# A change to a kernel

A Trainium2 kernel in raw Bass. Each change is traced through the code before it is run; then its result is given, and at the end why.

## The inputs

From the reference program:

~~~python
kernel_name = 'mk_dlrm_tower_d1_rec_r8_b9d384'
~~~

The reference program's inputs, by name, type and shape:

~~~text
dense_ctx: float32 [2048, 16]
ids: int32 [2048, 32]
tbl_0: float32 [1250, 256]
tbl_1: float32 [12500, 256]
tbl_2: float32 [1000, 256]
tbl_3: float32 [1250, 256]
tbl_4: float32 [1000, 256]
tbl_5: float32 [1000, 256]
tbl_6: float32 [1000, 256]
tbl_7: float32 [1250, 256]
tbl_8: float32 [1000, 256]
tbl_9: float32 [1000, 256]
tbl_10: float32 [1250, 256]
tbl_11: float32 [1250, 256]
tbl_12: float32 [12500, 256]
tbl_13: float32 [12500, 256]
tbl_14: float32 [1000, 256]
tbl_15: float32 [12500, 256]
tbl_16: float32 [12500, 256]
tbl_17: float32 [1250, 256]
tbl_18: float32 [1000, 256]
tbl_19: float32 [12500, 256]
tbl_20: float32 [1250, 256]
tbl_21: float32 [12500, 256]
tbl_22: float32 [12500, 256]
tbl_23: float32 [1250, 256]
tbl_24: float32 [1000, 256]
tbl_25: float32 [1250, 256]
tbl_26: float32 [1000, 256]
tbl_27: float32 [1000, 256]
tbl_28: float32 [1250, 256]
tbl_29: float32 [1000, 256]
tbl_30: float32 [1000, 256]
tbl_31: float32 [1250, 256]
W_top1: float32 [512, 512]
b_top1: float32 [512]
W_top2: float32 [512, 256]
b_top2: float32 [256]
W_top3: float32 [256, 1]
~~~

## The kernel

This version passes the check below.

~~~python
from contextlib import ExitStack
import numpy as np
import concourse.bass as bass
import concourse.mybir as mybir
FIELDS = 32
D = 256
P = 128
BATCH = 2048
CONTEXT = 16
HALF = FIELDS // 2
PAIRS = FIELDS * (FIELDS - 1) // 2
CYCLIC = FIELDS * (HALF - 1)
HIDDEN1 = 512
HIDDEN2 = 256
SMALL_ROWS = 1000
EVEN_FIELDS = [2, 4, 5]
ODD_FIELDS = [6, 8, 9]
SMALL_FIELDS = EVEN_FIELDS + ODD_FIELDS
SMALL = len(SMALL_FIELDS)
SLOTS = SMALL_FIELDS + [f for f in range(FIELDS) if f not in SMALL_FIELDS]
TILES = BATCH // P
def pair_order():
    upper = np.zeros((FIELDS, FIELDS), np.int64)
    rows, cols = np.triu_indices(FIELDS, k=1)
    upper[rows, cols] = upper[cols, rows] = np.arange(PAIRS)
    upper = upper[np.ix_(SLOTS, SLOTS)]
    order = [upper[i, (i + k) % FIELDS] for i in range(FIELDS) for k in range(1, HALF)]
    order += [upper[i, i + HALF] for i in range(HALF)]
    order += list(range(PAIRS, PAIRS + CONTEXT))
    return np.array(order)
def dlrm_tower(nc, dense_ctx, ids, small_ids, tables, w1, b1, w2, b2, w3, out):
    fp32 = mybir.dt.float32
    fp32r = mybir.dt.float32r
    int32 = mybir.dt.int32
    ALU = mybir.AluOpType
    ACT = mybir.ActivationFunctionType
    CHUNKS = D // P
    QUADS = P // FIELDS
    GROUPS = P // QUADS
    FEATURES = PAIRS + CONTEXT
    COLS = FIELDS - 1
    KC = FEATURES // P
    M1 = HIDDEN1 // P
    ZROW = FIELDS + HALF
    SUB = 8
    SP = SMALL_ROWS // SUB
    SP_WIDE = SP // 16 * 16
    EVENS = len(EVEN_FIELDS)
    PAIRED = [list(range(f, min(f + 2, FIELDS))) for f in range(SMALL, FIELDS, 2)]
    ODD_PAIRED = [list(range(f, min(f + 2, SMALL))) for f in range(EVENS, SMALL, 2)]
    UNITS = [(0, unit) for unit in PAIRED + ODD_PAIRED]
    BEGIN = [0, len(UNITS)]
    for later in range(1, TILES):
        UNITS += [(later, unit) for unit in PAIRED]
        BEGIN.append(len(UNITS))
    PLACES = 9
    ACT_UNITS = [0, 1, 2, 6, 8, 10, 12]
    RING = 4
    LOOK_AFTER = [2, 5, 8, 11]
    SPLIT_AFTER = [0, 2, 5, 8]
    EARLY_AFTER = [3, 4, 5, 6]
    TURN_FEATURES_AFTER = 6
    LAYER1_AFTER = [0, 1, 2, 3]
    LAYER2_AFTER = 6
    LAST_LAYER1_AFTER = [7, 8, 9, 10]
    LAST_LAYER2_AFTER = 11
    PARTS = 8
    GPP = GROUPS // PARTS
    BANK_GROUPS = GROUPS // 2
    HALVES = 2
    WIDE = 2 * COLS
    LAST_BANKS = 4
    LAST_GROUPS = GROUPS // LAST_BANKS
    AT_ONCE = 2
    STEPS = SUB // AT_ONCE
    IDS_RING = 3
    OUTS = 4 * CHUNKS
    LOOKUPS, FIRST = [], {}
    for step in range(-1, TILES):
        FIRST[step] = len(LOOKUPS)
        n = step + 1
        if step == -1:
            LOOKUPS += [(f, 0, 2) for f in range(EVENS)] + [(EVENS, 1, 2)]
        elif n < TILES and n % 2 == 0:
            LOOKUPS += [(f, n, 2) for f in range(EVENS)]
        elif n < TILES:
            LOOKUPS += [(f, n, min(2, TILES - n)) for f in range(EVENS + (n == 1), SMALL)]
    FIRST[TILES] = len(LOOKUPS)
    PRODUCTS = CHUNKS * SUB * 2
    ctx = ExitStack()
    with ctx:
        def sbuf(name, shape, dt=fp32):
            return ctx.enter_context(nc.sbuf_tensor(name, shape, dt))
        def psum(name, shape):
            return ctx.enter_context(nc.psum_tensor(name, shape, fp32))
        def sem(name):
            return ctx.enter_context(nc.semaphore(name))
        row_ids = sbuf("row_ids", [P, TILES, FIELDS], int32)
        ids_across = sbuf("ids_across", [P, IDS_RING, 2 * P], int32)
        row_numbers = sbuf("row_numbers", [SP, SUB], int32)
        sub_row = sbuf("sub_row", [SP, SUB])
        one_hot = [sbuf(f"one_hot{i}", [SP, SUB, 2 * P], fp32r) for i in range(2)]
        with nc.sbuf_tensor("landed", [SP, SMALL, SUB, 2, D], fp32) as landed:
            pass
        small = sbuf("small", [SP, SMALL, SUB, 2, D], fp32r)
        rows = sbuf("rows", [P, PLACES, 2, D])
        turned = sbuf("turned", [P, CHUNKS, P, FIELDS])
        ahead = sbuf("ahead", [P, SMALL, CHUNKS, 2 * P])
        products = sbuf("products", [P, COLS * (ZROW + 1)])
        area = sbuf("area", [P, SUB * D])
        w1_sb = sbuf("w1_sb", [P, KC, HIDDEN1])
        w2_sb = sbuf("w2_sb", [P, M1, HIDDEN2])
        w3_sb = sbuf("w3_sb", [P, HIDDEN2])
        b1_sb = sbuf("b1_sb", [P, M1])
        b2_sb = sbuf("b2_sb", [P, HIDDEN2])
        ident = sbuf("ident", [P, P])
        y_sb = sbuf("y_sb", [P, TILES])
        quad_ps = psum("quad_ps", [P, LAST_BANKS, 512])
        gram_ps = quad_ps[:, 0:2, :]
        turn_ps = [psum(f"turn_ps{i}", [P, 512]) for i in range(RING - 2)] + [quad_ps[:, b, :] for b in (2, 3)]
        look_ps = psum("look_ps", [P, 512])
        top_ps = psum("top_ps", [P, KC * P])
        features = area[:, 0:FEATURES]
        features_t = area[:, FEATURES:2 * FEATURES].rearrange("p (k s) -> p k s", k=KC)
        hidden1 = area[:, 2 * FEATURES:3 * FEATURES].rearrange("p (m s) -> p m s", m=M1)
        last_h1 = [top_ps, look_ps, turn_ps[0], turn_ps[1]]
        last_h2 = turn_ps[2]
        spare_ps = turn_ps[0]
        weighted = area[:, 3 * FEATURES:3 * FEATURES + HIDDEN2]
        y_rows = area[0:TILES, 0:P]
        high_ps = [bank[0:SP, 0:AT_ONCE * D].rearrange("p (r d) -> p r d", r=AT_ONCE)
                   for bank in (gram_ps[:, 1, :], top_ps)]
        square = products[:, 0:COLS * ZROW].rearrange("p (i j) -> p i j", j=ZROW)
        diagonal = products[:, :].rearrange("p (i k) -> p i k", k=ZROW + 1)
        row_ids_in = [sem(f"row_ids_in{i}") for i in range(2)]
        ids_across_in = [sem(f"ids_across_in{i}") for i in range(IDS_RING)]
        dense_in = sem("dense_in")
        weights_in = sem("weights_in")
        table_in = [sem(f"table_in{i}") for i in range(SMALL)]
        gathered = [sem(f"gathered{i}") for i in range(PLACES)]
        row_numbers_ready = sem("row_numbers_ready")
        ident_zero = sem("ident_zero")
        ident_ready = sem("ident_ready")
        sub_row_ready = sem("sub_row_ready")
        high_copied = sem("high_copied")
        low_parts = sem("low_parts")
        high_ready = sem("high_ready")
        one_hot_made = sem("one_hot_made")
        looked_up = sem("looked_up")
        look_kept = sem("look_kept")
        placed = sem("placed")
        turn_done = sem("turn_done")
        act_kept = sem("act_kept")
        dve_kept = sem("dve_kept")
        gram_done = sem("gram_done")
        last_gram_done = sem("last_gram_done")
        act_aligned = sem("act_aligned")
        dve_aligned = sem("dve_aligned")
        unfolded = sem("unfolded")
        last_wrapped = sem("last_wrapped")
        dve_picked = sem("dve_picked")
        wrapped = sem("wrapped")
        picked = sem("picked")
        ft_done = sem("ft_done")
        ft_kept = sem("ft_kept")
        h1_done = sem("h1_done")
        last_h1_done = sem("last_h1_done")
        h1_kept = sem("h1_kept")
        h2_done = sem("h2_done")
        h2_kept = sem("h2_kept")
        y_done = sem("y_done")
        y_turned = sem("y_turned")
        y_kept = sem("y_kept")
        y_out = sem("y_out")
        PICKS = 3
        LOADED = KC + 4
        def by_act(n):
            return n - BEGIN[UNITS[n][0]] in ACT_UNITS
        def n_act_kept(n):
            return sum(by_act(m) for m in range(n + 1))
        def n_dve_kept(n):
            return sum(not by_act(m) for m in range(n + 1))
        def n_gathered(n):
            return 16 * sum(len(UNITS[m][1]) for m in range(n % PLACES, n + 1, PLACES))
        def n_ids(n):
            return 16 * (n // IDS_RING + 1)
        block = ctx.enter_context(nc.Block())
        @block.sync
        def _(sp):
            def load_ids(n):
                f, t, tiles = LOOKUPS[n]
                if n >= IDS_RING:
                    sp.wait_ge(one_hot_made, n - IDS_RING + 1)
                sp.dma_start(ids_across[:, n % IDS_RING, 0:tiles * P],
                             small_ids[f, t * P:(t + tiles) * P].partition_broadcast(P),
                             ).then_inc(ids_across_in[n % IDS_RING], 16)
            def load_table(i):
                table = tables[i].rearrange("(p r) d -> p r d", r=SUB)
                sp.dma_start(landed[0:SP_WIDE, i, :, 1, :], table[0:SP_WIDE, :, :]).then_inc(table_in[i], 16)
                sp.dma_start(landed[SP_WIDE:SP, i, :, 1, :], table[SP_WIDE:SP, :, :]).then_inc(table_in[i], 16)
            def load_dense(t):
                if t > 0:
                    sp.wait_ge(ft_done, t)
                sp.dma_start(features[:, PAIRS:FEATURES], dense_ctx[t * P:(t + 1) * P, :]).then_inc(dense_in, 16)
            sp.dma_start(row_ids[:, 0, :], ids[:, 0, :]).then_inc(row_ids_in[0], 16)
            load_ids(0)
            load_table(0)
            load_ids(1)
            load_ids(2)
            load_table(1)
            sp.dma_start(row_ids[:, 1:TILES, :], ids[:, 1:TILES, :]).then_inc(row_ids_in[1], 16)
            load_ids(3)
            load_ids(4)
            for i in range(2, SMALL):
                load_table(i)
            load_dense(0)
            sp.dma_start(w2_sb[:, :, :], w2.rearrange("(k p) n -> p k n", p=P)).then_inc(weights_in, 16)
            sp.dma_start(w3_sb[:, :], w3.rearrange("n a -> (a n)").partition_broadcast(P)).then_inc(weights_in, 16)
            sp.dma_start(b1_sb[:, :], b1).then_inc(weights_in, 16)
            sp.dma_start(b2_sb[:, :], b2.partition_broadcast(P)).then_inc(weights_in, 16)
            for c in range(KC):
                sp.dma_start(w1_sb[:, c, :], w1[c * P:(c + 1) * P, :]).then_inc(weights_in, 16)
            load_ids(5)
            for t in range(TILES):
                if t + 2 in FIRST:
                    for n in range(FIRST[t + 1], FIRST[t + 2]):
                        load_ids(n)
                if t + 1 < TILES:
                    load_dense(t + 1)
            sp.wait_ge(y_kept, 1)
            sp.dma_start(out.rearrange("(t p) a -> t (p a)", p=P), y_rows).then_inc(y_out, 16)
            sp.wait_ge(y_out, 16)
        @block.gpsimd
        def _(pool):
            def gather(n):
                t, unit = UNITS[n]
                if n == 0 or n == BEGIN[1]:
                    pool.wait_ge(row_ids_in[t], 16)
                if n >= PLACES:
                    pool.wait_ge(turn_done, n - PLACES + 1)
                for j, f in enumerate(unit):
                    pool.indirect_dma_start(
                        out=rows[:, n % PLACES, j, :], out_offset=None, in_=tables[f],
                        in_offset=bass.IndirectOffsetOnAxis(ap=row_ids[:, t, f:f + 1], axis=0),
                    ).then_inc(gathered[n % PLACES], 16)
            pool.memset(ident[:, :], 0.0).then_inc(ident_zero, 1)
            pool.wait_ge(ident_zero, 1)
            pool.affine_select(out=ident[:, :], in_=ident[:, :], compare_op=ALU.not_equal, fill=1.0,
                               base=0, pattern=[[-1, P]], channel_multiplier=1).then_inc(ident_ready, 1)
            pool.iota(row_numbers[:, :], pattern=[[1, SUB]], base=0,
                      channel_multiplier=SUB).then_inc(row_numbers_ready, 1)
            for n in range(len(UNITS)):
                gather(n)
        @block.tensor
        def _(pe):
            def turn(n):
                _, unit = UNITS[n]
                pe.wait_ge(gathered[n % PLACES], n_gathered(n))
                if n >= RING:
                    if by_act(n - RING):
                        pe.wait_ge(act_kept, n_act_kept(n - RING))
                    else:
                        pe.wait_ge(dve_kept, n_dve_kept(n - RING))
                for c in range(CHUNKS):
                    for j in range(len(unit)):
                        at = (c * len(unit) + j) * P
                        last = pe.transpose(turn_ps[n % RING][:, at:at + P],
                                            rows[:, n % PLACES, j, c * P:(c + 1) * P], ident[:, :])
                last.then_inc(turn_done, 1)
            def look_up(n, first, end):
                f, _, tiles = LOOKUPS[n]
                width = tiles * P
                if first == 0:
                    pe.wait_ge(one_hot_made, n + 1)
                    if n < SMALL:
                        pe.wait_ge(low_parts, (f + 1) * STEPS)
                    if n > 0:
                        pe.wait_ge(look_kept, n)
                for k in range(first, end):
                    c, r, part = k // (2 * SUB), k // 2 % SUB, k % 2
                    last = pe.matmul(look_ps[:, c * width:(c + 1) * width],
                                     small[:, f, r, part, c * P:(c + 1) * P], one_hot[n % 2][:, r, 0:width],
                                     start=(r == 0 and part == 0), stop=(r == SUB - 1 and part == 1))
                if end == PRODUCTS:
                    last.then_inc(looked_up, 1)
            def gram(t, portion):
                if portion == 0:
                    pe.wait_ge(act_kept, n_act_kept(BEGIN[t + 1] - 1))
                    pe.wait_ge(dve_kept, n_dve_kept(BEGIN[t + 1] - 1))
                    pe.wait_ge(placed, 2 * t + 1)
                    if t > 0:
                        pe.wait_ge(unfolded, t)
                if t == 0 and portion == PARTS // 2:
                    pe.wait_ge(low_parts, SMALL * STEPS)
                for g in range(portion * GPP, (portion + 1) * GPP):
                    at = g % BANK_GROUPS * COLS
                    for c in range(CHUNKS):
                        for q in range(QUADS):
                            s = q * FIELDS + g
                            last = pe.matmul(gram_ps[q * FIELDS:(q + 1) * FIELDS, g // BANK_GROUPS, at:at + COLS],
                                             turned[:, c, s, :], turned[:, c, s, 0:COLS],
                                             start=(c == 0), stop=(c == CHUNKS - 1))
                if portion == PARTS - 1:
                    last.then_inc(gram_done, 1)
            def last_gram(portion):
                t = TILES - 1
                if portion == 0:
                    pe.wait_ge(act_kept, n_act_kept(BEGIN[t + 1] - 1))
                    pe.wait_ge(dve_kept, n_dve_kept(BEGIN[t + 1] - 1))
                    pe.wait_ge(placed, 2 * t + 1)
                    pe.wait_ge(unfolded, t)
                for g in range(portion * GPP, (portion + 1) * GPP):
                    at = g % LAST_GROUPS * WIDE
                    for c in range(CHUNKS):
                        for h in range(HALVES):
                            s = QUADS * g + 2 * h
                            pair = turned[:, c, s:s + 2, :]
                            last = pe.matmul(quad_ps[h * 2 * FIELDS:(h + 1) * 2 * FIELDS, g // LAST_GROUPS, at:at + WIDE],
                                             pair.rearrange("d s f -> d (s f)"), pair[:, :, 0:COLS], start=(c == 0), stop=(c == CHUNKS - 1))
                if (portion + 1) * GPP % LAST_GROUPS == 0:
                    last.then_inc(last_gram_done, 1)
            def turn_features(t):
                pe.wait_ge(picked, t * PICKS + 1)
                if t == TILES - 1:
                    pe.wait_ge(dve_picked, 1)
                if t > 0:
                    pe.wait_ge(y_done, t)
                for c in range(KC):
                    if c == KC - 1:
                        if t < TILES - 1:
                            pe.wait_ge(picked, (t + 1) * PICKS)
                        else:
                            pe.wait_ge(picked, t * PICKS + 2)
                            pe.wait_ge(dve_picked, 2)
                        pe.wait_ge(dense_in, (t + 1) * 16)
                    last = pe.transpose(top_ps[:, c * P:(c + 1) * P], features[:, c * P:(c + 1) * P], ident[:, :])
                last.then_inc(ft_done, 1)
            def layer1(t, m):
                if m == 0:
                    pe.wait_ge(ft_kept, t + 1)
                    if t == 0:
                        pe.wait_ge(weights_in, 16 * LOADED)
                bank = last_h1[m] if t == TILES - 1 else top_ps
                for c in range(KC):
                    last = pe.matmul(bank[:, m * P:(m + 1) * P], w1_sb[:, c, m * P:(m + 1) * P],
                                     features_t[:, c, :], start=(c == 0), stop=(c == KC - 1))
                if t == TILES - 1:
                    last.then_inc(last_h1_done, 1)
                elif m == M1 - 1:
                    last.then_inc(h1_done, 1)
            def layer2(t):
                if t < TILES - 1:
                    pe.wait_ge(h1_kept, (t + 1) * M1)
                for c in range(M1):
                    if t == TILES - 1:
                        pe.wait_ge(h1_kept, t * M1 + c + 1)
                    last = pe.matmul((last_h2 if t == TILES - 1 else top_ps)[:, 0:HIDDEN2], hidden1[:, c, :],
                                     w2_sb[:, c, :], start=(c == 0), stop=(c == M1 - 1))
                last.then_inc(h2_done, 1)
            def keep_running(times):
                for _ in range(times):
                    pe.matmul(spare_ps[:, :], ident[:, :], w1_sb[:, 0, :], start=True, stop=True)
            def turn_all(t):
                for i in range(len(EARLY_AFTER), BEGIN[t + 1] - BEGIN[t]):
                    turn(BEGIN[t] + i)
                    if i == TURN_FEATURES_AFTER:
                        turn_features(t - 1)
                    if t == TILES - 1 and i in LAST_LAYER1_AFTER:
                        layer1(t - 1, LAST_LAYER1_AFTER.index(i))
                    if t == TILES - 1 and i == LAST_LAYER2_AFTER:
                        layer2(t - 1)
            def look_between(t, k):
                made = FIRST[t + 1] - FIRST[t]
                for n in range(made):
                    begin, end = (n * (PARTS + 1) + made - 1) // made, ((n + 1) * (PARTS + 1) + made - 1) // made
                    if begin <= k < end:
                        look_up(FIRST[t] + n, PRODUCTS * (k - begin) // (end - begin),
                                PRODUCTS * (k + 1 - begin) // (end - begin))
            pe.wait_ge(ident_ready, 1)
            for i in range(BEGIN[1]):
                turn(i)
                if i in LOOK_AFTER:
                    look_up(LOOK_AFTER.index(i), 0, PRODUCTS)
            for t in range(TILES):
                if t > 0:
                    turn_all(t)
                for k in range(PARTS):
                    look_between(t, k)
                    if t < TILES - 1:
                        gram(t, k)
                    else:
                        last_gram(k)
                    if 0 < t < TILES - 1 and k in LAYER1_AFTER:
                        layer1(t - 1, LAYER1_AFTER.index(k))
                    if 0 < t < TILES - 1 and k == LAYER2_AFTER:
                        layer2(t - 1)
                    if k in EARLY_AFTER and t + 1 < TILES:
                        turn(BEGIN[t + 1] + EARLY_AFTER.index(k))
                look_between(t, PARTS)
            keep_running(2)
            turn_features(TILES - 1)
            for m in range(M1):
                layer1(TILES - 1, m)
            layer2(TILES - 1)
            pe.wait_ge(y_done, TILES)
            pe.transpose(top_ps[0:TILES, 0:P], y_sb[:, :], ident[:, :]).then_inc(y_turned, 1)
        @block.scalar
        def _(act):
            def keep_turned(n):
                t, unit = UNITS[n]
                act.wait_ge(turn_done, n + 1)
                if t > 0:
                    act.wait_ge(gram_done, t)
                f = unit[0]
                act.activation(turned[:, :, :, f:f + len(unit)],
                               turn_ps[n % RING][:, 0:CHUNKS * len(unit) * P].rearrange(
                                   "p (c f s) -> p c s f", c=CHUNKS, f=len(unit)), ACT.Copy).then_inc(act_kept, 1)
            def keep_looked_up(n):
                f, _, tiles = LOOKUPS[n]
                act.wait_ge(looked_up, n + 1)
                act.activation(ahead[:, f, :, 0:tiles * P],
                               look_ps[:, 0:CHUNKS * tiles * P].rearrange("p (c s) -> p c s", c=CHUNKS),
                               ACT.Copy).then_inc(look_kept, 1)
            def place(t):
                act.wait_ge(look_kept, FIRST[t] if t > 0 else EVENS)
                if t > 0:
                    act.wait_ge(gram_done, t)
                both = [(slice(0, EVENS), t % 2), (slice(EVENS, SMALL), 1 - t % 2)]
                for fs, half in both if t > 0 else both[:1]:
                    act.activation(turned[:, :, :, fs].rearrange("p c s f -> p f c s"),
                                   ahead[:, fs, :, half * P:(half + 1) * P], ACT.Copy).then_inc(placed, 1)
            def pick(t):
                act.wait_ge(unfolded, t + 1)
                act.activation(square[:, FIELDS - HALF + 1:COLS, FIELDS:ZROW],
                               square[:, FIELDS - HALF + 1:COLS, 0:HALF], ACT.Copy).then_inc(wrapped, 1)
                act.wait_ge(wrapped, t + 1)
                if t > 0:
                    act.wait_ge(ft_done, t)
                cyclic = features[:, 0:CYCLIC].rearrange("p (i k) -> p i k", i=FIELDS)
                act.activation(cyclic[:, 0:COLS, :], diagonal[:, 0:COLS, 1:HALF], ACT.Copy).then_inc(picked, 1)
                act.activation(cyclic[:, COLS, :], square[:, 0:HALF - 1, COLS], ACT.Copy).then_inc(picked, 1)
                act.activation(features[:, CYCLIC:PAIRS], diagonal[:, 0:HALF, HALF], ACT.Copy).then_inc(picked, 1)
            def align(b):
                act.wait_ge(last_gram_done, b + 1)
                both = quad_ps[:, b, 0:LAST_GROUPS * WIDE].rearrange("p (g h j) -> p h g j", h=2, j=COLS)
                for q in (1, 3):
                    at = slice(q * FIELDS, (q + 1) * FIELDS)
                    act.activation(both[at, 0, :, :], both[at, 1, :, :], ACT.Copy).then_inc(act_aligned, 1)
            def last_pick():
                act.wait_ge(unfolded, TILES)
                act.wait_ge(ft_done, TILES - 1)
                cyclic = features[:, 0:CYCLIC].rearrange("p (i k) -> p i k", i=FIELDS)
                act.activation(cyclic[:, 0:FIELDS - HALF + 1, :], diagonal[:, 0:FIELDS - HALF + 1, 1:HALF],
                               ACT.Copy).then_inc(picked, 1)
                act.activation(features[:, CYCLIC:PAIRS], diagonal[:, 0:HALF, HALF], ACT.Copy).then_inc(picked, 1)
            def keep_features(t):
                act.wait_ge(ft_done, t + 1)
                if t > 0:
                    act.wait_ge(h1_done, t)
                act.activation(features_t, top_ps[:, :].rearrange("p (k s) -> p k s", k=KC),
                               ACT.Copy).then_inc(ft_kept, 1)
            def keep_hidden1(t):
                if t < TILES - 1:
                    act.wait_ge(h1_done, t + 1)
                if t == 0:
                    act.wait_ge(weights_in, 16 * LOADED)
                else:
                    act.wait_ge(h2_done, t)
                for m in range(M1):
                    if t == TILES - 1:
                        act.wait_ge(last_h1_done, m + 1)
                    bank = last_h1[m] if t == TILES - 1 else top_ps
                    act.activation(hidden1[:, m, :], bank[:, m * P:(m + 1) * P], ACT.Relu,
                                   bias=b1_sb[:, m:m + 1]).then_inc(h1_kept, 1)
            def split_high(i):
                act.wait_ge(table_in[i], 32)
                act.activation(small[:, i, :, 0, :], landed[:, i, :, 1, :], ACT.Copy).then_inc(high_ready, 1)
                act.wait_ge(high_ready, i + 1)
                for k in range(STEPS):
                    n = i * STEPS + k
                    if n >= 2:
                        act.wait_ge(low_parts, n - 1)
                    act.activation(high_ps[n % 2], small[:, i, k * AT_ONCE:(k + 1) * AT_ONCE, 0, :],
                                   ACT.Copy).then_inc(high_copied, 1)
            for i in range(BEGIN[1]):
                if i in ACT_UNITS:
                    keep_turned(i)
                if i in SPLIT_AFTER:
                    split_high(SPLIT_AFTER.index(i))
                if i in LOOK_AFTER[:EVENS]:
                    keep_looked_up(LOOK_AFTER.index(i))
                if i == LOOK_AFTER[EVENS]:
                    place(0)
            keep_looked_up(EVENS)
            for i in range(len(SPLIT_AFTER), SMALL):
                split_high(i)
            for t in range(TILES):
                if t > 0:
                    for i in ACT_UNITS[:3]:
                        keep_turned(BEGIN[t] + i)
                    if FIRST[t] > FIRST[t - 1]:
                        keep_looked_up(FIRST[t] - 1)
                    pick(t - 1)
                    keep_turned(BEGIN[t] + ACT_UNITS[3])
                    keep_features(t - 1)
                    keep_turned(BEGIN[t] + ACT_UNITS[4])
                    place(t)
                    keep_turned(BEGIN[t] + ACT_UNITS[5])
                    if t == TILES - 1:
                        keep_hidden1(t - 1)
                    keep_turned(BEGIN[t] + ACT_UNITS[6])
                for n in range(FIRST[t], FIRST[t + 1] - 1):
                    keep_looked_up(n)
                    if 0 < t < TILES - 1 and n == FIRST[t]:
                        keep_hidden1(t - 1)
            align(0)
            align(2)
            last_pick()
            keep_features(TILES - 1)
            keep_hidden1(TILES - 1)
            act.wait_ge(y_turned, 1)
            act.activation(y_rows, top_ps[0:TILES, 0:P], ACT.Copy).then_inc(y_kept, 1)
        @block.vector
        def _(dve):
            def keep_turned(n):
                t, unit = UNITS[n]
                dve.wait_ge(turn_done, n + 1)
                if t > 0:
                    dve.wait_ge(gram_done, t)
                f = unit[0]
                dve.tensor_copy(turned[:, :, :, f:f + len(unit)],
                                turn_ps[n % RING][:, 0:CHUNKS * len(unit) * P].rearrange(
                                    "p (c f s) -> p c s f", c=CHUNKS, f=len(unit))).then_inc(dve_kept, 1)
            def unfold(t):
                dve.wait_ge(gram_done, t + 1)
                if t > 0:
                    dve.wait_ge(picked, t * PICKS)
                grams = gram_ps[:, :, 0:BANK_GROUPS * COLS].rearrange("p b (g j) -> p j b g", j=COLS)
                dve.transpose(square[:, 0:COLS, 0:FIELDS], grams).then_inc(unfolded, 1)
            def align(b):
                dve.wait_ge(last_gram_done, b + 1)
                both = quad_ps[:, b, 0:LAST_GROUPS * WIDE].rearrange("p (g h j) -> p h g j", h=2, j=COLS)
                for q in (1, 3):
                    at = slice(q * FIELDS, (q + 1) * FIELDS)
                    dve.tensor_copy(both[at, 0, :, :], both[at, 1, :, :]).then_inc(dve_aligned, 1)
            def last_unfold():
                dve.wait_ge(picked, (TILES - 1) * PICKS)
                dve.wait_ge(act_aligned, 4)
                dve.wait_ge(dve_aligned, 4)
                grams = quad_ps[:, :, 0:LAST_GROUPS * WIDE].rearrange("p b (g h j) -> p h j b g", h=2, j=COLS)
                dve.transpose(square[:, 0:COLS, 0:FIELDS], grams[:, 0, :, :, :]).then_inc(unfolded, 1)
            def last_pick():
                dve.wait_ge(unfolded, TILES)
                dve.tensor_copy(square[:, FIELDS - HALF + 1:COLS, FIELDS:ZROW],
                                square[:, FIELDS - HALF + 1:COLS, 0:HALF]).then_inc(last_wrapped, 1)
                dve.wait_ge(last_wrapped, 1)
                dve.wait_ge(ft_done, TILES - 1)
                cyclic = features[:, 0:CYCLIC].rearrange("p (i k) -> p i k", i=FIELDS)
                dve.tensor_copy(cyclic[:, FIELDS - HALF + 1:COLS, :],
                                diagonal[:, FIELDS - HALF + 1:COLS, 1:HALF]).then_inc(dve_picked, 1)
                dve.tensor_copy(cyclic[:, COLS, :], square[:, 0:HALF - 1, COLS]).then_inc(dve_picked, 1)
            def last_layers(t):
                dve.wait_ge(h2_done, t + 1)
                if t == 0:
                    dve.wait_ge(weights_in, 16 * LOADED)
                else:
                    dve.wait_ge(y_done, t)
                bank = last_h2 if t == TILES - 1 else top_ps
                biased = bank[:, HIDDEN2:2 * HIDDEN2]
                dve.tensor_tensor(biased, bank[:, 0:HIDDEN2], b2_sb[:, :], ALU.add).then_inc(h2_kept, 1)
                dve.wait_ge(h2_kept, t + 1)
                dve.scalar_tensor_tensor(out=weighted, in0=biased, scalar=0.0, in1=w3_sb[:, :],
                                         op0=ALU.max, op1=ALU.mult, accum_out=y_sb[:, t:t + 1]).then_inc(y_done, 1)
            def split_low(i):
                for k in range(STEPS):
                    n, part = i * STEPS + k, slice(k * AT_ONCE, (k + 1) * AT_ONCE)
                    dve.wait_ge(high_copied, n + 1)
                    dve.tensor_tensor(small[:, i, part, 1, :], landed[:, i, part, 1, :], high_ps[n % 2],
                                             ALU.subtract).then_inc(low_parts, 1)
            def make_one_hot(n):
                _, _, tiles = LOOKUPS[n]
                width = tiles * P
                dve.wait_ge(ids_across_in[n % IDS_RING], n_ids(n))
                if n >= 2:
                    dve.wait_ge(looked_up, n - 1)
                for r in range(SUB):
                    last = dve.tensor_scalar(one_hot[n % 2][:, r, 0:width], ids_across[0:SP, n % IDS_RING, 0:width],
                                             sub_row[:, r:r + 1], None, ALU.is_equal)
                last.then_inc(one_hot_made, 1)
            dve.wait_ge(row_numbers_ready, 1)
            dve.tensor_copy(sub_row[:, :], row_numbers[:, :]).then_inc(sub_row_ready, 1)
            dve.wait_ge(sub_row_ready, 1)
            make_one_hot(0)
            make_one_hot(1)
            for i in range(BEGIN[1]):
                if i not in ACT_UNITS:
                    keep_turned(i)
                if i in SPLIT_AFTER:
                    split_low(SPLIT_AFTER.index(i))
                if i in LOOK_AFTER[:2]:
                    make_one_hot(LOOK_AFTER.index(i) + 2)
            make_one_hot(EVENS + 1)
            for i in range(len(SPLIT_AFTER), SMALL):
                split_low(i)
            for t in range(TILES):
                if t > 0:
                    unfold(t - 1)
                    for n in range(BEGIN[t], BEGIN[t + 1]):
                        if not by_act(n):
                            keep_turned(n)
                for n in range(FIRST[t] + 1, FIRST[t + 1] + 1):
                    if n < len(LOOKUPS):
                        make_one_hot(n)
                if t > 0:
                    last_layers(t - 1)
            align(1)
            align(3)
            last_unfold()
            last_pick()
            last_layers(TILES - 1)
def kernel(**inputs):
    import concourse.bacc as bacc
    from concourse.bass_utils import run_bass_kernel_spmd
    nc = bacc.Bacc("TRN2", target_bir_lowering=False, num_devices=1)
    laid = {name: np.ascontiguousarray(a) for name, a in inputs.items()}
    laid["W_top1"] = np.ascontiguousarray(laid["W_top1"][pair_order()])
    by_slot = laid["ids"][:, SLOTS]
    by_slot[-P:] = by_slot[-P:].reshape(P // FIELDS, FIELDS, -1).transpose(1, 0, 2).reshape(P, -1)
    laid["small_ids"] = np.ascontiguousarray(by_slot[:, :SMALL].T)
    laid["ids"] = np.ascontiguousarray(by_slot.reshape(TILES, P, FIELDS).transpose(1, 0, 2))
    laid["b_top1"] = np.ascontiguousarray(laid["b_top1"].reshape(-1, P).T)
    arrays, aps = {}, {}
    for name, a in laid.items():
        arrays[f"in_{name}"] = a
        aps[name] = nc.dram_tensor(f"in_{name}", a.shape, mybir.dt.from_np(a.dtype), kind="ExternalInput").ap()
    out = nc.dram_tensor("out_y", (BATCH, 1), mybir.dt.float32, kind="ExternalOutput").ap()
    dlrm_tower(nc, aps["dense_ctx"], aps["ids"], aps["small_ids"], [aps[f"tbl_{f}"] for f in SLOTS],
               aps["W_top1"], aps["b_top1"], aps["W_top2"], aps["b_top2"], aps["W_top3"], out)
    r = run_bass_kernel_spmd(nc, [arrays], core_ids=[0])
    return r.results[0]["out_y"]
~~~

## The check

Each version is built for the chip and then run in the instruction-level simulator with its race detector on. The run must end, and the outputs must be finite and agree with the reference within bounds. A version can fail by a data race, a semaphore race, a deadlock, NaN or inf, wrong values, a read of memory that it has not written, or a refusal by the build. The simulator fills memory that was never written with NaN and refuses most reads of bytes that still belong to an earlier tile.

## Change 1, to the kernel above

~~~diff
--- before.py
+++ after.py
@@ -13,8 +13,8 @@
 HIDDEN1 = 512
 HIDDEN2 = 256
 SMALL_ROWS = 1000
-EVEN_FIELDS = [2, 4, 5]
-ODD_FIELDS = [6, 8, 9]
+EVEN_FIELDS = [2, 4, 5, 6]
+ODD_FIELDS = [8, 9, 14]
 SMALL_FIELDS = EVEN_FIELDS + ODD_FIELDS
 SMALL = len(SMALL_FIELDS)
 SLOTS = SMALL_FIELDS + [f for f in range(FIELDS) if f not in SMALL_FIELDS]
@@ -57,7 +57,8 @@
     ACT_UNITS = [0, 1, 2, 6, 8, 10, 12]
     RING = 4
     LOOK_AFTER = [2, 5, 8, 11]
-    SPLIT_AFTER = [0, 2, 5, 8]
+    HIGH_AFTER = [0, 2, 5, 7, 8, 10, 12]
+    LOW_AFTER = [0, 2, 5, 7, 9, 11, 13]
     EARLY_AFTER = [3, 4, 5, 6]
     TURN_FEATURES_AFTER = 6
     LAYER1_AFTER = [0, 1, 2, 3]
@@ -71,8 +72,8 @@
     WIDE = 2 * COLS
     LAST_BANKS = 4
     LAST_GROUPS = GROUPS // LAST_BANKS
-    AT_ONCE = 2
-    STEPS = SUB // AT_ONCE
+    IDS_ROWS = 3
+    KEPT = 2 * EVENS + SMALL - EVENS
     IDS_RING = 3
     OUTS = 4 * CHUNKS
     LOOKUPS, FIRST = [], {}
@@ -80,11 +81,11 @@
         FIRST[step] = len(LOOKUPS)
         n = step + 1
         if step == -1:
-            LOOKUPS += [(f, 0, 2) for f in range(EVENS)] + [(EVENS, 1, 2)]
+            LOOKUPS += [(f, 0, 2) for f in range(EVENS)]
         elif n < TILES and n % 2 == 0:
             LOOKUPS += [(f, n, 2) for f in range(EVENS)]
         elif n < TILES:
-            LOOKUPS += [(f, n, min(2, TILES - n)) for f in range(EVENS + (n == 1), SMALL)]
+            LOOKUPS += [(f, n, min(2, TILES - n)) for f in range(EVENS, SMALL)]
     FIRST[TILES] = len(LOOKUPS)
     PRODUCTS = CHUNKS * SUB * 2
     ctx = ExitStack()
@@ -95,19 +96,21 @@
             return ctx.enter_context(nc.psum_tensor(name, shape, fp32))
         def sem(name):
             return ctx.enter_context(nc.semaphore(name))
-        row_ids = sbuf("row_ids", [P, TILES, FIELDS], int32)
+        row_ids = sbuf("row_ids", [P, IDS_ROWS, FIELDS], int32)
         ids_across = sbuf("ids_across", [P, IDS_RING, 2 * P], int32)
         row_numbers = sbuf("row_numbers", [SP, SUB], int32)
         sub_row = sbuf("sub_row", [SP, SUB])
         one_hot = [sbuf(f"one_hot{i}", [SP, SUB, 2 * P], fp32r) for i in range(2)]
-        with nc.sbuf_tensor("landed", [SP, SMALL, SUB, 2, D], fp32) as landed:
-            pass
-        small = sbuf("small", [SP, SMALL, SUB, 2, D], fp32r)
+        small, landed = [], []
+        for f in range(SMALL):
+            with nc.sbuf_tensor(f"landed{f}", [SP, SUB, 2, D], fp32) as table_landed:
+                landed.append(table_landed)
+            small.append(sbuf(f"small{f}", [SP, SUB, 2, D], fp32r))
         rows = sbuf("rows", [P, PLACES, 2, D])
         turned = sbuf("turned", [P, CHUNKS, P, FIELDS])
-        ahead = sbuf("ahead", [P, SMALL, CHUNKS, 2 * P])
+        ahead = sbuf("ahead", [P, KEPT, CHUNKS, P])
         products = sbuf("products", [P, COLS * (ZROW + 1)])
-        area = sbuf("area", [P, SUB * D])
+        area = sbuf("area", [P, 3 * FEATURES])
         w1_sb = sbuf("w1_sb", [P, KC, HIDDEN1])
         w2_sb = sbuf("w2_sb", [P, M1, HIDDEN2])
         w3_sb = sbuf("w3_sb", [P, HIDDEN2])
@@ -126,13 +129,11 @@
         last_h1 = [top_ps, look_ps, turn_ps[0], turn_ps[1]]
         last_h2 = turn_ps[2]
         spare_ps = turn_ps[0]
-        weighted = area[:, 3 * FEATURES:3 * FEATURES + HIDDEN2]
+        weighted = area[:, 2 * FEATURES:2 * FEATURES + HIDDEN2]
         y_rows = area[0:TILES, 0:P]
-        high_ps = [bank[0:SP, 0:AT_ONCE * D].rearrange("p (r d) -> p r d", r=AT_ONCE)
-                   for bank in (gram_ps[:, 1, :], top_ps)]
         square = products[:, 0:COLS * ZROW].rearrange("p (i j) -> p i j", j=ZROW)
         diagonal = products[:, :].rearrange("p (i k) -> p i k", k=ZROW + 1)
-        row_ids_in = [sem(f"row_ids_in{i}") for i in range(2)]
+        row_ids_in = [sem(f"row_ids_in{i}") for i in range(IDS_ROWS)]
         ids_across_in = [sem(f"ids_across_in{i}") for i in range(IDS_RING)]
         dense_in = sem("dense_in")
         weights_in = sem("weights_in")
@@ -142,7 +143,6 @@
         ident_zero = sem("ident_zero")
         ident_ready = sem("ident_ready")
         sub_row_ready = sem("sub_row_ready")
-        high_copied = sem("high_copied")
         low_parts = sem("low_parts")
         high_ready = sem("high_ready")
         one_hot_made = sem("one_hot_made")
@@ -182,6 +182,9 @@
             return sum(not by_act(m) for m in range(n + 1))
         def n_gathered(n):
             return 16 * sum(len(UNITS[m][1]) for m in range(n % PLACES, n + 1, PLACES))
+        def kept_slots(f, tiles):
+            away = EVENS if f < EVENS else 2 * EVENS
+            return slice(f % EVENS, f % EVENS + (tiles - 1) * away + 1, away)
         def n_ids(n):
             return 16 * (n // IDS_RING + 1)
         block = ctx.enter_context(nc.Block())
@@ -196,21 +199,24 @@
                              ).then_inc(ids_across_in[n % IDS_RING], 16)
             def load_table(i):
                 table = tables[i].rearrange("(p r) d -> p r d", r=SUB)
-                sp.dma_start(landed[0:SP_WIDE, i, :, 1, :], table[0:SP_WIDE, :, :]).then_inc(table_in[i], 16)
-                sp.dma_start(landed[SP_WIDE:SP, i, :, 1, :], table[SP_WIDE:SP, :, :]).then_inc(table_in[i], 16)
+                sp.dma_start(landed[i][0:SP_WIDE, :, 1, :], table[0:SP_WIDE, :, :]).then_inc(table_in[i], 16)
+                sp.dma_start(landed[i][SP_WIDE:SP, :, 1, :], table[SP_WIDE:SP, :, :]).then_inc(table_in[i], 16)
             def load_dense(t):
                 if t > 0:
                     sp.wait_ge(ft_done, t)
                 sp.dma_start(features[:, PAIRS:FEATURES], dense_ctx[t * P:(t + 1) * P, :]).then_inc(dense_in, 16)
-            sp.dma_start(row_ids[:, 0, :], ids[:, 0, :]).then_inc(row_ids_in[0], 16)
+            def load_rows(t):
+                if t >= IDS_ROWS:
+                    sp.wait_ge(turn_done, BEGIN[t - IDS_ROWS + 1])
+                sp.dma_start(row_ids[:, t % IDS_ROWS, :], ids[:, t, :]).then_inc(row_ids_in[t % IDS_ROWS], 16)
+            load_rows(0)
             load_ids(0)
             load_table(0)
             load_ids(1)
             load_ids(2)
             load_table(1)
-            sp.dma_start(row_ids[:, 1:TILES, :], ids[:, 1:TILES, :]).then_inc(row_ids_in[1], 16)
-            load_ids(3)
-            load_ids(4)
+            load_rows(1)
+            load_rows(2)
             for i in range(2, SMALL):
                 load_table(i)
             load_dense(0)
@@ -220,11 +226,15 @@
             sp.dma_start(b2_sb[:, :], b2.partition_broadcast(P)).then_inc(weights_in, 16)
             for c in range(KC):
                 sp.dma_start(w1_sb[:, c, :], w1[c * P:(c + 1) * P, :]).then_inc(weights_in, 16)
+            load_ids(3)
+            load_ids(4)
             load_ids(5)
             for t in range(TILES):
                 if t + 2 in FIRST:
-                    for n in range(FIRST[t + 1], FIRST[t + 2]):
+                    for n in range(max(FIRST[t + 1], 6), FIRST[t + 2]):
                         load_ids(n)
+                if t + IDS_ROWS < TILES:
+                    load_rows(t + IDS_ROWS)
                 if t + 1 < TILES:
                     load_dense(t + 1)
             sp.wait_ge(y_kept, 1)
@@ -234,14 +244,14 @@
         def _(pool):
             def gather(n):
                 t, unit = UNITS[n]
-                if n == 0 or n == BEGIN[1]:
-                    pool.wait_ge(row_ids_in[t], 16)
+                if n == BEGIN[t]:
+                    pool.wait_ge(row_ids_in[t % IDS_ROWS], 16 * (t // IDS_ROWS + 1))
                 if n >= PLACES:
                     pool.wait_ge(turn_done, n - PLACES + 1)
                 for j, f in enumerate(unit):
                     pool.indirect_dma_start(
                         out=rows[:, n % PLACES, j, :], out_offset=None, in_=tables[f],
-                        in_offset=bass.IndirectOffsetOnAxis(ap=row_ids[:, t, f:f + 1], axis=0),
+                        in_offset=bass.IndirectOffsetOnAxis(ap=row_ids[:, t % IDS_ROWS, f:f + 1], axis=0),
                     ).then_inc(gathered[n % PLACES], 16)
             pool.memset(ident[:, :], 0.0).then_inc(ident_zero, 1)
             pool.wait_ge(ident_zero, 1)
@@ -273,13 +283,13 @@
                 if first == 0:
                     pe.wait_ge(one_hot_made, n + 1)
                     if n < SMALL:
-                        pe.wait_ge(low_parts, (f + 1) * STEPS)
+                        pe.wait_ge(low_parts, f + 1)
                     if n > 0:
                         pe.wait_ge(look_kept, n)
                 for k in range(first, end):
                     c, r, part = k // (2 * SUB), k // 2 % SUB, k % 2
                     last = pe.matmul(look_ps[:, c * width:(c + 1) * width],
-                                     small[:, f, r, part, c * P:(c + 1) * P], one_hot[n % 2][:, r, 0:width],
+                                     small[f][:, r, part, c * P:(c + 1) * P], one_hot[n % 2][:, r, 0:width],
                                      start=(r == 0 and part == 0), stop=(r == SUB - 1 and part == 1))
                 if end == PRODUCTS:
                     last.then_inc(looked_up, 1)
@@ -290,8 +300,6 @@
                     pe.wait_ge(placed, 2 * t + 1)
                     if t > 0:
                         pe.wait_ge(unfolded, t)
-                if t == 0 and portion == PARTS // 2:
-                    pe.wait_ge(low_parts, SMALL * STEPS)
                 for g in range(portion * GPP, (portion + 1) * GPP):
                     at = g % BANK_GROUPS * COLS
                     for c in range(CHUNKS):
@@ -418,17 +426,19 @@
             def keep_looked_up(n):
                 f, _, tiles = LOOKUPS[n]
                 act.wait_ge(looked_up, n + 1)
-                act.activation(ahead[:, f, :, 0:tiles * P],
-                               look_ps[:, 0:CHUNKS * tiles * P].rearrange("p (c s) -> p c s", c=CHUNKS),
+                act.activation(ahead[:, kept_slots(f, tiles), :, :],
+                               look_ps[:, 0:CHUNKS * tiles * P].rearrange("p (c t s) -> p t c s", c=CHUNKS, t=tiles),
                                ACT.Copy).then_inc(look_kept, 1)
             def place(t):
                 act.wait_ge(look_kept, FIRST[t] if t > 0 else EVENS)
                 if t > 0:
                     act.wait_ge(gram_done, t)
-                both = [(slice(0, EVENS), t % 2), (slice(EVENS, SMALL), 1 - t % 2)]
-                for fs, half in both if t > 0 else both[:1]:
+                evens = slice(t % 2 * EVENS, (t % 2 + 1) * EVENS)
+                odds = slice((1 - t % 2) * 2 * EVENS, (1 - t % 2) * 2 * EVENS + SMALL - EVENS)
+                both = [(slice(0, EVENS), evens), (slice(EVENS, SMALL), odds)]
+                for fs, kept in both if t > 0 else both[:1]:
                     act.activation(turned[:, :, :, fs].rearrange("p c s f -> p f c s"),
-                                   ahead[:, fs, :, half * P:(half + 1) * P], ACT.Copy).then_inc(placed, 1)
+                                   ahead[:, kept, :, :], ACT.Copy).then_inc(placed, 1)
             def pick(t):
                 act.wait_ge(unfolded, t + 1)
                 act.activation(square[:, FIELDS - HALF + 1:COLS, FIELDS:ZROW],
@@ -474,26 +484,15 @@
                                    bias=b1_sb[:, m:m + 1]).then_inc(h1_kept, 1)
             def split_high(i):
                 act.wait_ge(table_in[i], 32)
-                act.activation(small[:, i, :, 0, :], landed[:, i, :, 1, :], ACT.Copy).then_inc(high_ready, 1)
-                act.wait_ge(high_ready, i + 1)
-                for k in range(STEPS):
-                    n = i * STEPS + k
-                    if n >= 2:
-                        act.wait_ge(low_parts, n - 1)
-                    act.activation(high_ps[n % 2], small[:, i, k * AT_ONCE:(k + 1) * AT_ONCE, 0, :],
-                                   ACT.Copy).then_inc(high_copied, 1)
+                act.activation(small[i][:, :, 0, :], landed[i][:, :, 1, :], ACT.Copy).then_inc(high_ready, 1)
             for i in range(BEGIN[1]):
                 if i in ACT_UNITS:
                     keep_turned(i)
-                if i in SPLIT_AFTER:
-                    split_high(SPLIT_AFTER.index(i))
-                if i in LOOK_AFTER[:EVENS]:
+                if i in HIGH_AFTER:
+                    split_high(HIGH_AFTER.index(i))
+                if i in LOOK_AFTER:
                     keep_looked_up(LOOK_AFTER.index(i))
-                if i == LOOK_AFTER[EVENS]:
-                    place(0)
-            keep_looked_up(EVENS)
-            for i in range(len(SPLIT_AFTER), SMALL):
-                split_high(i)
+            place(0)
             for t in range(TILES):
                 if t > 0:
                     for i in ACT_UNITS[:3]:
@@ -572,11 +571,9 @@
                 dve.scalar_tensor_tensor(out=weighted, in0=biased, scalar=0.0, in1=w3_sb[:, :],
                                          op0=ALU.max, op1=ALU.mult, accum_out=y_sb[:, t:t + 1]).then_inc(y_done, 1)
             def split_low(i):
-                for k in range(STEPS):
-                    n, part = i * STEPS + k, slice(k * AT_ONCE, (k + 1) * AT_ONCE)
-                    dve.wait_ge(high_copied, n + 1)
-                    dve.tensor_tensor(small[:, i, part, 1, :], landed[:, i, part, 1, :], high_ps[n % 2],
-                                             ALU.subtract).then_inc(low_parts, 1)
+                dve.wait_ge(high_ready, i + 1)
+                dve.tensor_tensor(small[i][:, :, 1, :], landed[i][:, :, 1, :], small[i][:, :, 0, :],
+                                  ALU.subtract).then_inc(low_parts, 1)
             def make_one_hot(n):
                 _, _, tiles = LOOKUPS[n]
                 width = tiles * P
@@ -595,13 +592,10 @@
             for i in range(BEGIN[1]):
                 if i not in ACT_UNITS:
                     keep_turned(i)
-                if i in SPLIT_AFTER:
-                    split_low(SPLIT_AFTER.index(i))
-                if i in LOOK_AFTER[:2]:
+                if i in LOW_AFTER:
+                    split_low(LOW_AFTER.index(i))
+                if i in LOOK_AFTER[:-1]:
                     make_one_hot(LOOK_AFTER.index(i) + 2)
-            make_one_hot(EVENS + 1)
-            for i in range(len(SPLIT_AFTER), SMALL):
-                split_low(i)
             for t in range(TILES):
                 if t > 0:
                     unfold(t - 1)
@@ -621,7 +615,7 @@
 def kernel(**inputs):
     import concourse.bacc as bacc
     from concourse.bass_utils import run_bass_kernel_spmd
-    nc = bacc.Bacc("TRN2", target_bir_lowering=False, num_devices=1)
+    nc = bacc.Bacc("TRN2", target_bir_lowering=False, num_devices=1, dynamic_dma_scratch_size=4096)
     laid = {name: np.ascontiguousarray(a) for name, a in inputs.items()}
     laid["W_top1"] = np.ascontiguousarray(laid["W_top1"][pair_order()])
     by_slot = laid["ids"][:, SLOTS]
~~~

### Trace

1. Hunks in order.
- Field lists: EVENS goes 3 to 4, SMALL 6 to 7. `SLOTS`, `UNITS`, `LOOKUPS` and `FIRST` follow.
- `SPLIT_AFTER` becomes `HIGH_AFTER` and `LOW_AFTER`. `AT_ONCE` and `STEPS` go; `IDS_ROWS` and `KEPT` arrive.
- Step -1 of `LOOKUPS` loses the extra odd lookup; odd steps lose `(n == 1)`.
- `row_ids` becomes a ring of 3; `small` and `landed` become lists, each pair at one address; `ahead` has 11 slots; `area` has 1536 columns.
- `weighted` moves to column 1024; `high_ps` and `high_copied` go.
- SP: `load_rows` is new; `load_ids(3)` and `load_ids(4)` move after the weights; the loop starts at `max(FIRST[t + 1], 6)`.
- Pool: waits on `row_ids_in[t % IDS_ROWS]`.
- PE: `low_parts` counts tables; the portion-4 wait goes.
- ACT and DVE: new split schedule, new `ahead` slots, `place(0)` after the first loop.
- DMA scratch is 4096.

2. Tables by hand. PAIRED is range(7,32,2), 13 units with [31] alone last. ODD_PAIRED is [4,5],[6]. BEGIN[1] = 15, as with six fields, and later tiles have 13 units, so `ACT_UNITS` up to 12 still fits. LOOKUPS: step -1 adds f 0..3, so FIRST[0] = 4. Step 0 (n=1) adds f 4,5,6, so FIRST[1] = 7. Step 1 adds four, FIRST[2] = 11. FIRST[3] = 14, and FIRST[15] = FIRST[16] = 56. Under the old lists FIRST[1] was 4 + 2 = 6.

3. Does SBUF fit? Bytes per partition: row_ids 384, ids_across 3072, row_numbers and sub_row 64, one_hot 16384, small 7 x 16384 = 114688, rows 18432, turned 32768, ahead 11264, products 6076, area 6144, w1 8192, w2 4096, w3 1024, b1 16, b2 1024, ident 512, y_sb 64. The sum is 224204. The Trainium skill's SBUF page gives 224 KiB active less the descriptor scratch; with 4096 for scratch that is about 225,100, leaving about 900 bytes. The old sum is 212556 against about 212,800, so the arithmetic matches a kernel that built. Whether a 4096-byte scratch is enough for the gathers' descriptors, the Trainium skill does not say.

4. Is the in-place split ordered? `small[i][:, :, 0, :]` is written by ACT from part 1 after `table_in[i]` reaches 32. DVE's `dve.wait_ge(high_ready, i + 1)` precedes its subtract, which reads part 1 and part 0 and rewrites part 1 at the same elements. ACT has finished reading by that increment. PE waits `low_parts, f + 1`. Removing the portion-4 wait is matched by removing `high_ps`, whose banks it guarded.

5. Do the `ahead` slots collide? Even f uses f and f+4; odd f=4..6 uses 0..2 for an odd tile and 8..10 for the next. Lookup 4 writes slot 0, which held tile 0's evens. It ends at portion k=2 (begin 0, end 3 of 9), after `gram(0, 0)` waited `placed, 1`, so `place(0)` had read slot 0. For t=1, made=4, lookup 7 also ends at k=2, after placed reached 3. `place(1)` takes slots 4..7 and 0..2, `place(2)` 0..3 and 8..10, all matching. The end bound 2+8+1 = 11 stays inside KEPT.

6. `weighted` now lies over `hidden1` (columns 1024 to 1535). Could ACT write the next hidden1 while DVE writes weighted? keep_hidden1(t+1) waits for layer1 of t+1, which follows `turn_features(t+1)` with `pe.wait_ge(y_done, t)` in its own numbering, so last_layers(t) has finished. In the other direction, `h2_done` orders PE's reads before weighted.

7. The row ring: `load_rows(3)` waits turn_done 15, so tile 0's gathers, the readers of slot 0, have completed. The Pool wait for tile 3 is 32 on row_ids_in[0]. Each increment follows the earlier wait.

8. First loop order. DVE at i=2: split_low(1), make_one_hot(2) waiting looked_up 1; PE's look_up(0) follows turn(2) and needs low_parts 1, done at i=0. At i=5: make_one_hot(3) waits looked_up 2, whose low_parts 2 came at i=2. At i=8: make_one_hot(4) waits looked_up 3, whose low_parts 3 came at i=5 and one_hot_made 3 at i=2. At i=11 look_up(3) needs low_parts 4, given at i=7. No cycle shows up to here. SP reaches load_ids(3), (4), (5) with waits of one_hot_made 1, 2, 3, all satisfiable.

9. Is every lookup's id row loaded? Before the SP loop: 0, 1, 2, 3, 4, 5. At t=0 the line `for n in range(max(FIRST[t + 1], 6), FIRST[t + 2])` gives range(max(7, 6), 11), that is 7, 8, 9, 10. At t=1 it is range(11, 14). Nothing calls `load_ids(6)`: the max only raises a start below 6, and here the start is 7. Lookup 6 is (f=6, t=1, 2 tiles), so it is a real one.

10. Following it. DVE at t=0 runs `range(FIRST[0] + 1, FIRST[1] + 1)` = 5, 6, 7. make_one_hot(6) waits `ids_across_in[0]` for n_ids(6) = 16 x 3 = 48. That semaphore gets 16 from load 0 and 16 from load 3, so 32. The next load in that slot is 9, and `sp.wait_ge(one_hot_made, 9 - 3 + 1)` asks for 7 sets, which includes set 6. SP passes 7 (needs 5) and 8 (needs 6), then stops at 9. DVE stops at 48. PE's look_up(6) waits one_hot_made 7 and stops too, with ACT behind it. No other instruction increments ids_across_in[0], so the cycle holds on every schedule.

11. Weighing. Space, the splits, the slots and the overlaid area close. The missing sixth id load closes a cycle SP to DVE to SP during tile 0, on any timing and before any output. The smaller open question is the 4096-byte scratch, which the printed lines do not decide. The forecast is a hang.

Verdict before the run: it deadlocks (chance of passing: 3 in 100).

### Result

The version deadlocked.

~~~text
DeadlockException: Deadlock detected!
simulate(): machine quiescent with 6 timeline(s) still parked — deadlock:
  Core 0: DVE waits for SP, SP waits for DVE.
  Core 0: DVE is stuck at I-10208 (EventSemaphore, just before kernel.py:584): ids_across_in0 (Sem103) is 32 and must be >= 48. SP I-92 (DMACopy, kernel.py:197) would add 16, but SP is stuck at it; 15 more instructions would add to it.
  Core 0: SP is stuck at I-92 (DMACopy, kernel.py:197): one_hot_made (Sem130) is 6 and must be >= 7. DVE I-10216 (TensorScalarPtr, kernel.py:584) would add 1, but comes 8 instructions after I-10208, where DVE is stuck; 49 more instructions would add to it.
  Core 0: PE is stuck at I-2187 (EventSemaphore, just before kernel.py:291): one_hot_made (Sem130) is 6 and must be >= 7. DVE I-10216 (TensorScalarPtr, kernel.py:584) would add 1, but comes 8 instructions after I-10208, where DVE is stuck; 49 more instructions would add to it.
  Core 0: PL is stuck at I-430 (RegisterMove, just before kernel.py:252): turn_done (Sem134) is 18 and must be >= 19. PE I-2235 (Matmult, kernel.py:277) would add 1, but comes 47 instructions after I-2187, where PE is stuck; 191 more instructions would add to it.
  Core 0: ACT is stuck at I-9379 (Activation, kernel.py:423): gram_done (Sem137) is 0 and must be >= 1. PE I-2278 (Matmult, kernel.py:308) would add 1, but comes 90 instructions after I-2187, where PE is stuck; 14 more instructions would add to it.
~~~

## Trying a fix

Steps 9 and 10 found it: DVE wants 48 on ids_across_in0 for lookup 6, holds 32, and SP waits for one_hot_made 7 at load 9. The repair must issue load_ids(6) before the tile loop, whose first range starts at 7.

~~~diff
--- before.py
+++ after.py
@@ -230,4 +230,5 @@
             load_ids(4)
             load_ids(5)
+            load_ids(6)
             for t in range(TILES):
                 if t + 2 in FIRST:
~~~

Load 6 waits for one_hot_made 4, which DVE reaches after i = 5, and brings ids_across_in0 to 48. Set 6 then gives the seventh count that load 9 needs. Loads 7 to 55 follow once each. The row ring, the ahead slots and the overlaid weighted area stay ordered in later tiles. What remains is the values from field 14's table and the 4096-byte scratch, neither of which the deadlocked run reached in full. Chance of passing: 86 in 100.

The patched version passed the check.

The run confirms the repair: with load 6 issued, all outputs agree with the reference; the patched version was not run on a chip. The patch cures the fault and gives up nothing of the change. The loads remain literal calls, and the floor of 6 in `max(FIRST[t + 1], 6)` now has no effect, so field lists that give a larger `FIRST[1]` would open the gap again; tying the calls to `FIRST[1]` would mend that.

## Why change 1 failed

The rule comes from the code: each lookup needs its own load into `ids_across`, and `n_ids(n)` counts those loads per ring slot. In the first kernel `FIRST[1]` was 6, so the literal loads 0 to 5 met the loop's start exactly. A chip, not run, would hang as well: the waits cannot be met, and the Trainium skill's page on debugging hangs names unsatisfiable semaphore waits as a cause.

The trace in hindsight. The forecast before the first run was right, and steps 9 and 10 decided it.

Three sentences need correction. Step 10 says "No other instruction increments ids_across_in[0]"; the message counts 15 more, which are SP's later loads into that slot, all behind the stuck load 9, so the cycle still holds. Step 1 says "odd steps lose `(n == 1)`"; the branch is taken for odd `n`, and `n = step + 1`, so these are the even steps, as step 2 counts them. Step 11 speaks of the "missing sixth id load"; loads 0 to 5 are the first six, so `load_ids(6)` is the seventh.

The deadlocked run already showed that the build accepts the SBUF total of step 3 and that the first loop of step 8 runs through. The patched version keeps the 4096-byte scratch, the in-place split, the `ahead` slots and the overlaid `weighted`, so those doubts are settled for this check. Whether the scratch is enough on a chip was not tested.

To carry over. When a change alters the length of a work list, add up the index ranges of every producer loop, literal calls and `max` floors included, and check that they meet without a gap or an overlap. Then compare each ring slot's load count with the value its consumer waits for.
